# A change to a kernel

A Trainium2 kernel in raw Bass. Each change is traced through the code before it is run; then its result is given, and at the end why.

## The inputs

From the reference program:

~~~python
kernel_name = 'mk_seq_postln_d1_jaxref_r8_ddb7d6'
~~~

The reference program's inputs, by name, type and shape:

~~~text
L0_attn_x: float32 [2, 1024, 128]
L0_attn_norm_m_w: float32 [128]
L0_attn_in_proj_w: float32 [512, 128]
L0_attn_conv_w: float32 [256, 1, 4]
L0_attn_conv_b: float32 [256]
L0_attn_x_proj_w: float32 [33, 256]
L0_attn_dt_w: float32 [256, 1]
L0_attn_dt_b: float32 [256]
L0_attn_A_log: float32 [256, 16]
L0_attn_D_skip: float32 [256]
L0_attn_out_proj_w: float32 [128, 256]
L0_attn_norm_attn_w: float32 [128]
L0_attn_q_w: float32 [128, 128]
L0_attn_k_w: float32 [64, 128]
L0_attn_v_w: float32 [64, 128]
L0_attn_o_w: float32 [128, 128]
L0_attn_norm_ffn_w: float32 [128]
L0_attn_gate_w: float32 [341, 128]
L0_attn_up_w: float32 [341, 128]
L0_attn_down_w: float32 [128, 341]
L0_ffn_w1: float32 [128, 512]
L0_ffn_b1: float32 [512]
L0_ffn_w2: float32 [512, 128]
L0_ffn_b2: float32 [128]
~~~

## The kernel

This version passes the check below. Parts that the changes do not touch are left out, as marked.

~~~python
import concourse.bass as bass
from concourse import mybir
from contextlib import ExitStack
BATCH, SEQ, D = 2, 1024, 128
DI, NSTATE, DCONV = 256, 16, 4
HEADS, KV, HD = 4, 2, 32
FFN, MLP = 341, 512
CT = 512
NC = SEQ // CT
NH = DI // 128
NS, DS = 4, 32
NG, DG = NSTATE // NS, DI // DS
QT = SEQ // 128
FM = [128, 128, FFN - 256]
MM = MLP // 128
# ... lines 16 to 21 left out
def offsets(cols):
    at, out = 0, {}
# ... lines 24 to 27 left out
W_AT, W_ALL = offsets(W_COLS)
C_AT, C_ALL = offsets(C_COLS)
W_FIRST = W_AT["out"][0]
SIGNALS = {
    "a_ready": 1, "nega_ready": 1, "square_ready": 8, "meansq_ready": 8, "log_ready": 8, "rstd_ready": 8, "xn_ready": 2,
    "inproj_ready": 8, "tanh_ready": 8, "gated_ready": 8,
    "dtraw_ready": 2, "bcraw_ready": 2, "bc1_ready": 2, "bcrest_ready": 2, "bc2_ready": 2, "bcparts_ready": 2,
    "dtpre_ready": 4, "abs_ready": 2, "expabs_ready": 2, "log1p_ready": 2,
    "u_ready": 2, "resid_ready": 2, "relulog_ready": 2, "delta_ready": 2, "du0_ready": 1, "du1_ready": 1,
# ... lines 37 to 43 stand in the diff
    "maxrow_b_stored": 2, "scorest_ready": 48, "probs_ready": 48, "pv_ready": 12, "logden_ready": 2,
# ... lines 45 to 51 stand in the diff
def build(nc, x, wts, cst, convw, b2, out):
    fp32, bf16 = mybir.dt.float32, mybir.dt.bfloat16
    ALU, ACT, AX = mybir.AluOpType, mybir.ActivationFunctionType, mybir.AxisListType
    LN_EXP = "natural_log_exp_and_others"
    ctx = ExitStack()
    with ctx:
        def sb(name, shape, dt=fp32):
            return ctx.enter_context(nc.sbuf_tensor(name, shape, dt))
# ... lines 60 to 63 left out
        def W(name, a=0, b=None):
            at, n = W_AT[name]
            return w_sb[:, at + a:at + (n if b is None else b)]
# ... lines 67 to 73 stand in the diff
        wdt_sb = sb("wdt_sb", [128, NH, 128])
        wout_sb = sb("wout_sb", [128, NH, D])
        wq_sb = sb("wq_sb", [128, D])
        wk_sb = sb("wk_sb", [128, HEADS, HD])
        wv_sb = sb("wv_sb", [128, KV * HD])
# ... lines 79 to 88 left out
        x_sb = sb("x_sb", [128, SEQ])
# ... lines 90 to 102 left out
        NDEC, NDRV, NST, NHC = 6, 4, 12, 4
        decay_sb = sb("decay_sb", [128, NDEC, CT])
        drive_sb = sb("drive_sb", [128, NDRV, CT])
        state_sb = sb("state_sb", [128, NST, CT])
        hc_sb = sb("hc_sb", [128, NHC, CT])
        y_sb = dt_sb
# ... lines 109 to 115 left out
        h1_sb = zs_sb[:, 0, :, :].rearrange("p a t -> p (a t)")
        xn2_sb = e_sb[:, 0, :, :].rearrange("p a t -> p (a t)")
        attn_sb = l_sb[:, 1, :, :].rearrange("p a t -> p (a t)")
        vt_sb = sb("vt_sb", [128, QT, KV * HD])
        crep_b = crep_sb[:, :, :, :].rearrange("p c g t -> p (c g t)").bitcast(bf16)
        part_sb = [crep_b[:, 2 * SEQ * n:2 * SEQ * (n + 1)].rearrange("p (w t) -> p w t", w=2) for n in range(3)]
        rest_sb = drive_sb[:, :, :].rearrange("p (c w) t -> p c w t", c=NC)
        state_b = state_sb[:, :, :].rearrange("p a t -> p (a t)").bitcast(bf16)
        qstack = state_b[:, 0:2 * HEADS * SEQ].rearrange("p (m h t) -> p m h t", m=2, h=HEADS)
# ... lines 125 to 131 stand in the diff
        rden_sb = rstd_sb
        h2_sb = du_sb[:, 0, :, :].rearrange("p a t -> p (a t)")
        swi_sb = brep_sb[:, :, 0:3, :]
        s_sb = delta_sb[:, 0, :, :]
        ln1_sb = delta_sb[:, 1, :, :]
        gelu_sb = crep_sb
        stats_sb = sb("stats_sb", [128, QT, 6])
# ... lines 139 to 141 left out
        rs2_sb = sb("rs2_sb", [128, QT])
        ps = ctx.enter_context(nc.psum_tensor("ps", [128, 8 * CT], fp32))
        def bank(k, a=0, b=CT, rows=slice(0, 128)):
            return ps[rows, k * CT + a:k * CT + b]
        DU_BANK = [2, 6]
        XPROJ_BANK = [4, 6]
        B_BANK, C_BANK = [2, 0, 6, 6], [4, 4, 6, 6]
# ... lines 149 to 155 stand in the diff
        x_loaded = sem("x_loaded")
        out_free = sem("out_free")
        setup_dve = sem("setup_dve")
        setup_pool = sem("setup_pool")
        S = {name: sem(name) for name in SIGNALS}
        def twice(tile):
            return tile.rearrange("p (w t) -> p w t", w=1).to_broadcast([128, 2, CT])
        def turns(b):
            def wait(eng, name, k):
                eng.wait_ge(S[name], b * SIGNALS[name] + k)
            return wait
        def stack_target(u):
            c, m, pair = stack_unit(u)
            at = slice(c * CT, (c + 1) * CT)
            return kstack[0:96, m, :, at] if pair == 0 else qstack[0:96, m, 2 * pair - 2:2 * pair, at]
# ... lines 171 to 173 left out
        def _(sp):
            sp.dma_start(x_sb[:, :], x[:, 0:SEQ]).then_inc(x_loaded, 16)
            sp.dma_start(c_sb[:, :], cst).then_inc(consts_loaded, 16)
# ... lines 177 to 188 stand in the diff
        @block.gpsimd
        def _(pool):
            nc.gpsimd.memset(xn_sb[:, 0:DCONV - 1], 0.0)
            nc.gpsimd.memset(eps_sb[:, 0:1], EPS_RMS)
            nc.gpsimd.memset(eps_sb[:, 1:2], EPS_LN).then_inc(setup_pool, 1)
# ... lines 194 to 203 left out
            for n, scale in ((0, 0.5), (1, 1.0)):
                last = nc.gpsimd.tensor_scalar(selbc_sb[:, 16 * n:16 * n + 16, :],
                                               C("sum")[:, 16 * n:16 * n + 16].rearrange("p (n a) -> p n a", a=1)
                                               .to_broadcast([128, 16, 32]), scale, 1.0, ALU.mult, ALU.mult)
            last.then_inc(setup_pool, 1)
# ... lines 209 to 221 left out
            nc.gpsimd.tensor_copy(identb[:, :], C("ident"))
            nc.gpsimd.tensor_copy(maskb[:, :], C("mask")).then_inc(setup_pool, 1)
            with pool.Fori(0, BATCH) as b:
                wait = turns(b)
# ... lines 226 to 228 left out
                for k in range(32):
# ... lines 230 to 238 left out
                    nc.gpsimd.tensor_tensor(hc_sb[:, slot:slot + 2, :], state_sb[:, st:st + 2, :],
                                            twice(crep_sb[:, c, ng, :]), ALU.mult).then_inc(S["hc_ready"], 1)
                for c in range(NC):
                    at = slice(c * CT, (c + 1) * CT)
# ... lines 243 to 248 stand in the diff
            def squares(src, k):
                nc.scalar.activation(sq_sb[:, k % 2, :], src, ACT.Square).then_inc(S["square_ready"], 1)
            def rstd(wait, k, eps):
                wait(act, "meansq_ready", k + 1)
                nc.scalar.activation(log_sb[:, k % 2, :], bank(MEANSQ[k]), ACT.Ln,
                                     bias=eps_sb[:, eps:eps + 1]).then_inc(S["log_ready"], 1)
# ... lines 255 to 268 stand in the diff
                act.wait_ge(setup_dve, N_SETUP_DVE)
                def tanh_x(u):
                    wait(act, "inproj_ready", u + 1)
                    half = u % 2
                    nc.scalar.activation(v_sb[:, u, :], bank(IN_BANK[u]), ACT.Identity, bias=W("cb", half, half + 1))
# ... lines 274 to 279 left out
                def bc_part1(c):
                    wait(act, "bcraw_ready", c + 1)
                    nc.scalar.activation(bc1_sb[0:96, c, :], bank(XPROJ_BANK[c], rows=slice(0, 96)),
                                         ACT.Copy).then_inc(S["bc1_ready"], 1)
                def bc_part2(c):
                    wait(act, "bcrest_ready", c + 1)
                    nc.scalar.activation(bc2_sb[0:96, c, :], bcrest_sb[0:96, c, :],
                                         ACT.Copy).then_inc(S["bc2_ready"], 1)
# ... lines 288 to 322 left out
                act.wait_ge(out_free, 16 * b + 16)
                wait(act, "nega_ready", 1)
                for i in range(64):
# ... lines 326 to 331 left out
                    nc.scalar.activation(decay_sb[:, i % NDEC, :], bank(s), ACT.Exp,
                                         scale=nega_sb[:, col:col + 1]).then_inc(S["decay_ready"], 1)
# ... lines 334 to 340 left out
                        store_c1(3)
                    if i == 9:
# ... lines 343 to 368 stand in the diff
                                         banks(0, 2, rows=slice(96, 98)), ACT.Copy).then_inc(S["maxrow_a_stored"], 1)
                def exponential(v):
# ... lines 371 to 376 left out
                def inverse_sum(c):
                    wait(act, "pv_ready", 4 if c == 0 else 12)
                    nc.scalar.activation(log_sb[:, c, :], bank(7), ACT.Ln).then_inc(S["logden_ready"], 1)
# ... lines 380 to 390 left out
                for c in range(NC):
                    wait(act, "h2_ready", c + 1)
                    squares(h2_sb[:, c * CT:(c + 1) * CT], 4 + c)
                    rstd(wait, 4 + c, 0)
                act.preload_act_table_set("exp_and_others")
                for u in range(6):
                    rows = slice(0, FM[u % 3])
# ... lines 398 to 403 left out
                for c in range(NC):
                    wait(act, "centered_ready", c + 1)
                    squares(bank(4 + c), 6 + c)
                for c in range(NC):
                    rstd(wait, 6 + c, 1)
                for u in range(8):
                    m = u % MM
                    wait(act, "mlp_ready", u + 1)
# ... lines 412 to 417 stand in the diff
                wait(act, "logvar_ready", 1)
                nc.scalar.activation(rs2_sb[:, :], lv_sb[:, :], ACT.Exp,
                                     scale=-0.5).then_inc(S["rstd2_ready"], 1)
        @block.vector
        def _(dve):
            nc.vector.memset(kstack[96:98, 0, :, :], 1.0)
            dve.wait_ge(loaded, 32)
            nc.vector.tensor_scalar(win_sb[:, :], W("in"), W("nm"), None, ALU.mult).then_inc(setup_dve, 1)
            nc.vector.tensor_scalar(cbh_sb[:, :], W("cb"), 0.5, None, ALU.mult).then_inc(setup_dve, 1)
            dve.wait_ge(setup_dve, 2)
            for j in range(DCONV):
# ... lines 429 to 442 stand in the diff
                    nc.vector.scalar_tensor_tensor(out=xs_sb[:, u // 2, u % 2, :], in0=th_sb[:, u, :], scalar=1.0,
                                                   in1=v_sb[:, u, :], op0=ALU.add,
                                                   op1=ALU.mult).then_inc(S["gated_ready"], 1)
                def gate_z(u):
                    wait(dve, "tanh_ready", u + 1)
                    zs = zs_sb[:, u // 2 - 2, u % 2, :]
                    nc.vector.scalar_tensor_tensor(out=zs, in0=zs, scalar=1.0, in1=bank(IN_BANK[u]), op0=ALU.add,
                                                   op1=ALU.mult).then_inc(S["gated_ready"], 1)
                def dt(c):
                    wait(dve, "dtraw_ready", c + 1)
                    for h in range(NH):
                        nc.vector.tensor_scalar(dt_sb[:, c, h, :], bank(XPROJ_BANK[c] + 1), W("dtw", h, h + 1),
                                                W("dtb", h, h + 1), ALU.mult, ALU.add).then_inc(S["dtpre_ready"], 1)
                def bc_rest(c):
                    wait(dve, "bc1_ready", c + 1)
                    nc.vector.scalar_tensor_tensor(out=bcrest_sb[0:96, c, :], in0=bc1_sb[0:96, c, :],
                                                   scalar=C("less1")[0:96, :],
                                                   in1=bank(XPROJ_BANK[c], rows=slice(0, 96)), op0=ALU.mult,
                                                   op1=ALU.add).then_inc(S["bcrest_ready"], 1)
                def bc_parts(c):
                    wait(dve, "bc2_ready", c + 1)
                    nc.vector.scalar_tensor_tensor(out=bc_sb[0:96, c, :], in0=bc2_sb[0:96, c, :],
                                                   scalar=C("less2")[0:96, :], in1=bcrest_sb[0:96, c, :],
                                                   op0=ALU.mult, op1=ALU.add).then_inc(S["bcparts_ready"], 1)
                def store_c0(k):
                    wait(dve, "crep_ready", k + 1)
                    nc.vector.tensor_copy(crep_sb[:, 0, 2 * k:2 * k + 2, :],
                                          banks(C_BANK[k], 2)).then_inc(S["crep0_stored"], 1)
# ... lines 471 to 522 left out
                def finish_y(k):
                    h, c = k // NC, k % NC
                    wait(dve, "hc_summed", 32 * h + 8 * c + 24)
                    nc.vector.scalar_tensor_tensor(out=y_sb[:, c, h, :], in0=xs_sb[:, c, h, :],
                                                   scalar=dskh_sb[:, h:h + 1], in1=bank(4 + c), op0=ALU.mult,
                                                   op1=ALU.add).then_inc(S["yskip_ready"], 1)
                    wait(dve, "yskip_ready", k + 1)
                    nc.vector.tensor_tensor(y_sb[:, c, h, :], y_sb[:, c, h, :], zs_sb[:, c, h, :],
                                            ALU.mult).then_inc(S["y_ready"], 1)
                drive(0)
                for i in range(64):
# ... lines 534 to 536 left out
                    wait(dve, "decay_ready", i + 1)
                    if i % 2 == 0:
                        wait(dve, "drive_ready", i // 2 + 1)
# ... lines 540 to 545 left out
                    nc.vector.tensor_tensor_scan(state_sb[:, i % NST, :], decay_sb[:, i % NDEC, :],
                                                 drive_sb[:, i % NDRV, :], first,
                                                 ALU.mult, ALU.add).then_inc(S["state_ready"], 1)
# ... lines 549 to 551 left out
                        delta(1)
                    if i in (2, 8, 11):
# ... lines 554 to 582 stand in the diff
                    nc.vector.tensor_copy(maxpart_sb[:, c, :, 0], m).then_inc(S["maxpart_ready"], 1)
                    wait(dve, "maxpart_ready", 2 * c + 1)
# ... lines 585 to 587 left out
                    nc.vector.tensor_copy(qstack[96:98, 0, 2:4, c * CT:(c + 1) * CT],
                                          banks(2, 2, rows=slice(96, 98))).then_inc(S["maxrow_b_stored"], 1)
# ... lines 590 to 593 left out
                for n in range(QT * HEADS):
                    K = (n // HEADS + 1) * 128
# ... lines 596 to 601 stand in the diff
                weighted_values(1)
                for c in range(NC):
                    wait(dve, "oproj_ready", c + 1)
                    nc.vector.tensor_tensor(h2_sb[:, c * CT:(c + 1) * CT], h1_sb[:, c * CT:(c + 1) * CT], bank(c),
                                            ALU.add).then_inc(S["h2_ready"], 1)
                for c in range(NC):
                    wait(dve, "rstd_ready", 4 + c + 1)
                    nc.vector.tensor_tensor(xn2_sb[:, c * CT:(c + 1) * CT], h2_sb[:, c * CT:(c + 1) * CT],
                                            rstd_sb[:, c, :], ALU.mult).then_inc(S["xn3_ready"], 1)
                for u in range(6):
                    c, m = u // 3, u % 3
                    rows = slice(0, FM[m])
# ... lines 614 to 618 left out
                    nc.vector.tensor_tensor(swi_sb[rows, c, m, :], v_sb[rows, u % 4, :],
                                            bank(2 * (u % 2) + 1, rows=rows), ALU.mult).then_inc(S["swiglu_ready"], 1)
                for c in range(NC):
                    wait(dve, "down_ready", c + 1)
                    nc.vector.tensor_tensor(s_sb[:, c, :], h2_sb[:, c * CT:(c + 1) * CT], bank(6 + c),
                                            ALU.add).then_inc(S["h3_ready"], 1)
                    wait(dve, "h3_ready", c + 1)
                    nc.vector.tensor_tensor(s_sb[:, c, :], s_sb[:, c, :], x_sb[:, c * CT:(c + 1) * CT],
                                            ALU.add).then_inc(S["sum_ready"], 1)
                for c in range(NC):
                    wait(dve, "rstd_ready", 6 + c + 1)
                    nc.vector.tensor_tensor(ln1_sb[:, c, :], rstd_sb[:, c, :], bank(4 + c),
                                            ALU.mult).then_inc(S["ln1_ready"], 1)
                for t in range(QT):
                    wait(dve, "mlpout_ready", t // 4 + 1)
                    nc.vector.bn_stats(stats_sb[:, t, :], bank(6 + t // 4, (t % 4) * 128, (t % 4) * 128 + 128)
                                       ).then_inc(S["stats_ready"], 1)
                wait(dve, "stats_ready", QT)
# ... lines 637 to 642 stand in the diff
                for t in range(QT):
                    last = nc.vector.tensor_scalar(out_sb[:, t, :],
                                                   bank(6 + t // 4, (t % 4) * 128, (t % 4) * 128 + 128),
                                                   mv_sb[:, t, 0:1], rs2_sb[:, t:t + 1], ALU.subtract, ALU.mult)
                last.then_inc(S["out_ready"], 1)
        @block.tensor
        def _(pe):
            mm = nc.tensor.matmul
            def meansq(wait, k):
                wait(pe, "square_ready", k + 1)
# ... lines 653 to 663 stand in the diff
                    wait(pe, "xn_ready", c + 1)
                    if u == 4:
# ... lines 666 to 670 left out
                    if u < 4:
                        for j in range(DCONV):
                            last = mm(bank(IN_BANK[u]), wconv_sb[:, j, half * 128:(half + 1) * 128],
                                      xn_sb[:, c * CT + j:c * CT + j + CT], start=(j == 0), stop=(j == DCONV - 1))
                    else:
                        last = mm(bank(IN_BANK[u]), win_sb[:, DI + half * 128:DI + (half + 1) * 128],
                                  xn_sb[:, DCONV - 1 + c * CT:DCONV - 1 + (c + 1) * CT], start=True, stop=True)
                    last.then_inc(S["inproj_ready"], 1)
                def x_proj_dt(c):
                    wait(pe, "gated_ready", 2 * c + 2)
                    for h in range(NH):
                        last = mm(bank(XPROJ_BANK[c] + 1), wdt_sb[:, h, :], xs_sb[:, c, h, :], start=(h == 0),
                                  stop=(h == NH - 1))
                    last.then_inc(S["dtraw_ready"], 1)
                def x_proj_bc(c):
                    for h in range(NH):
                        last = mm(bank(XPROJ_BANK[c], rows=slice(0, 96)),
                                  wbc_sb[:, h, :, :].rearrange("p a n -> p (a n)"), xs_sb[:, c, h, :],
                                  start=(h == 0), stop=(h == NH - 1))
                    last.then_inc(S["bcraw_ready"], 1)
                def spread_b(k):
# ... lines 692 to 698 left out
                    for w in range(2):
                        n = 4 * (2 * (k % 2) + w)
                        last = mm(bank(B_BANK[k] + w), selbc_sb[0:96, n:n + 4, :].rearrange("p n r -> p (n r)"),
                                  bc_sb[0:96, c, :], start=True, stop=True)
                    last.then_inc(S["brep_ready"], 1)
                def spread_c(k):
# ... lines 705 to 711 left out
                    for w in range(2):
                        n = 16 + 4 * (2 * (k % 2) + w)
                        last = mm(bank(C_BANK[k] + w), selbc_sb[0:96, n:n + 4, :].rearrange("p n r -> p (n r)"),
                                  bc_sb[0:96, c, :], start=True, stop=True)
                    last.then_inc(S["crep_ready"], 1)
                for u in range(3):
                    in_proj(u)
                pe.wait_ge(setup_pool, 2)
# ... lines 720 to 728 left out
                def spread(q, k, src, ready):
                    pr, c, _, _ = scan_tile(8 * q)
                    for s in range(2):
                        h, j = (2 * pr + s) // 4, (2 * pr + s) % 4
# ... lines 733 to 738 stand in the diff
                wait(pe, "du0_ready", 1)
                spread(0, DU_BANK[0], du_sb, "durep_ready")
# ... lines 741 to 750 left out
                for i in range(64):
# ... lines 752 to 755 left out
                    if i == 2:
                        wait(pe, "decay_ready", 8)
                        spread(1, 0, delta_sb, "drep_ready")
                    if i == 4:
# ... lines 760 to 765 stand in the diff
                        wait(pe, "drive_ready", 4 * q)
                        spread(q + 1, DU_BANK[(q + 1) % 2], du_sb, "durep_ready")
                    if i % 8 == 0 and 1 < q < 8:
                        wait(pe, "decay_ready", 8 * q)
                        spread(q, 0, delta_sb, "drep_ready")
                    if pr == 2 and ng == 0 and s == 0:
                        wait(pe, "yskip_ready", c + 1)
# ... lines 773 to 812 stand in the diff
                        mm(bank(scores_bank(n) + k0 // CT, 0, k1 - k0), qstack[0:96, 0, h, i * 128:(i + 1) * 128],
                           kstack[0:96, 0, h // 2, k0:k1], start=True, stop=(k1 < K))
                    mm(bank(scores_bank(n) + k0 // CT, k1 - k0 - 128, k1 - k0), identb[:, :], maskb[:, :],
                       start=False, stop=True).then_inc(S["scores_ready"], 1)
                def max_rows(c):
                    wait(pe, "maxpart_ready", 2 * c + 2)
                    for h in range(HEADS):
                        for i in range(4):
                            last = mm(bank(h, i * 128, (i + 1) * 128, rows=slice(96, 98)),
                                      maxpart_sb[:, c, i * HEADS + h, :], identb[:, :], start=True, stop=True)
                    last.then_inc(S["maxrow_ready"], 1)
                def scores_t(v):
                    c, j, h, q0 = st_unit(v)
                    if v in (0, 16):
# ... lines 827 to 832 stand in the diff
                        wait(pe, "probs_ready", v - 5)
                    elif v >= 20:
                        wait(pe, "probs_ready", 16)
                    o = bank(st_bank(v), q0, CT)
                    at = slice(c * CT + q0, (c + 1) * CT)
                    mm(o, kstack[0:98, 0, h // 2, j * 128:(j + 1) * 128], qstack[0:98, 0, h, at], start=True,
                       stop=False)
                    last = mm(o, kstack[0:96, 1, h // 2, j * 128:(j + 1) * 128], qstack[0:96, 1, h, at], start=False,
                              stop=(j < 4 * c))
                    if j >= 4 * c:
                        last = mm(bank(st_bank(v), q0, q0 + 128), maskb[:, :], identb[:, :], start=False, stop=True)
                    last.then_inc(S["scorest_ready"], 1)
                def weighted(g):
# ... lines 846 to 849 left out
                    for k in (6, 7):
                        for h in range(HEADS):
                            kv = h // (HEADS // KV)
                            last = mm(bank(k, q0, CT, rows=slice(32 * h, 32 * h + 32)),
                                      vt_sb[:, j, kv * HD:(kv + 1) * HD] if k == 6 else C("ones")[:, 0:32],
                                      pt_sb[:, g % 2, h, q0:CT], start=(j == 0), stop=(j == 4 * c + 3))
                    last.then_inc(S["pv_ready"], 1)
                def stack(u):
# ... lines 858 to 865 stand in the diff
                        row = 64 * e if pair == 0 else 64 * (pair - 1) + 32 * e
                        rows = slice(row, row + 32)
                        for g, n in enumerate(parts[m]):
                            last = mm(bank(4 + 2 * (u % 2) + e, rows=slice(32 * g, 32 * g + 32)), identb[:, rows],
                                      part_sb[n][:, which, c * CT:(c + 1) * CT], start=True, stop=True)
# ... lines 871 to 880 stand in the diff
                    scores_t(v)
# ... lines 882 to 895 left out
                for c in range(NC):
                    meansq(wait, 4 + c)
                for u in range(6):
                    c, m = u // 3, u % 3
                    rows = slice(0, FM[m])
# ... lines 901 to 908 left out
                for c in range(NC):
                    for m in range(3):
                        wait(pe, "swiglu_ready", 3 * c + m + 1)
                        last = mm(bank(6 + c), wdown_sb[0:FM[m], m, :], swi_sb[0:FM[m], c, m, :], start=(m == 0),
                                  stop=(m == 2))
                    last.then_inc(S["down_ready"], 1)
                for c in range(NC):
                    wait(pe, "sum_ready", c + 1)
                    mm(bank(4 + c), C("center"), s_sb[:, c, :], start=True,
                       stop=True).then_inc(S["centered_ready"], 1)
                for c in range(NC):
                    meansq(wait, 6 + c)
                for u in range(8):
                    c, m = u // MM, u % MM
                    wait(pe, "ln1_ready", c + 1)
                    if u >= 4:
                        wait(pe, "gelu_ready", u - 3)
# ... lines 926 to 939 stand in the diff
def stack_unit(u):
    return u // 6, u // 3 % 2, u % 3
def stack_reader(u):
    return "stack_b_stored" if u == 1 else "stack_a_stored"
# ... lines 944 to 949 stand in the diff
def st_unit(v):
    c, g = (0, v // 4) if v < 16 else (1, v // 4 - 4)
    return c, g, v % 4, max(0, (g - 4 * c) * 128)
def kernel(**inputs):
    import numpy as np
# ... lines 955 to 975 left out
    consts = {
        "ident": eye, "center": eye - np.float32(1 / 128), "mean": np.full((128, 128), 1 / 128, np.float32),
        "selD": (p % 32 == q % 32).astype(np.float32),
        "sum": (p % 32 == np.arange(32)[None, :]).astype(np.float32),
        "mask": np.where(q > p, np.float32(-1e30), np.float32(0)),
        "ones": np.ones((128, 128), np.float32),
        "less1": -(p // 32 >= 1).astype(np.float32), "less2": -(p // 32 >= 2).astype(np.float32),
    }
# ... lines 984 to 990 stand in the diff
    out = nc.dram_tensor("out", (128, BATCH * QT, D), mybir.dt.float32, kind="ExternalOutput").ap()
    build(nc, *args, out)
    r = run_bass_kernel_spmd(nc, [arrays], core_ids=[0])
    return np.ascontiguousarray(r.results[0]["out"].transpose(1, 0, 2)).reshape(BATCH, SEQ, D)
~~~

## The check

Each version is built for the chip and then run in the instruction-level simulator with its race detector on. The run must end, and the outputs must be finite and agree with the reference within bounds. A version can fail by a data race, a semaphore race, a deadlock, NaN or inf, wrong values, a read of memory that it has not written, or a refusal by the build. The simulator fills memory that was never written with NaN and refuses most reads of bytes that still belong to an earlier tile.

## Change 1, to the kernel above

~~~diff
--- before.py
+++ after.py
@@ -37,7 +37,7 @@
     "brep_ready": 4, "crep_ready": 4, "brep_stored": 4, "crep0_stored": 2, "crep1_stored": 2,
     "drep_ready": 8, "durep_ready": 8, "decay_ready": 64, "drive_ready": 32, "state_ready": 64,
     "hc_ready": 32, "hc_summed": 64, "yskip_ready": 4, "y_ready": 4,
-    "outproj_ready": 2, "h1_ready": 2, "xn2_ready": 2, "qk_ready": 2, "v_ready": 2, "v_stored": 2,
+    "outproj_ready": 2, "h1_ready": 2, "xn2_ready": 2, "qk_ready": 2, "v_ready": 1, "v_stored": 1,
     "part1_ready": 2, "rest1_ready": 2, "part2_ready": 2, "part3_ready": 2,
     "stack_ready": 12, "stack_a_stored": 11, "stack_b_stored": 1,
     "scores_ready": 32, "max_ready": 32, "maxpart_ready": 4, "maxrow_ready": 2, "maxrow_a_stored": 2,
@@ -45,7 +45,7 @@
     "rden_ready": 2, "attn_stored": 2,
     "oproj_ready": 2, "h2_ready": 2, "xn3_ready": 2,
     "gateup_ready": 6, "gtanh_ready": 6, "gsilu_ready": 6, "swiglu_ready": 6,
-    "down_ready": 2, "h3_ready": 2, "sum_ready": 2, "centered_ready": 2, "ln1_ready": 2,
+    "down_ready": 2, "h3_ready": 2, "sum_ready": 2, "centered_ready": 2, "ln1_ready": 2, "ln1bias_ready": 2,
     "mlp_ready": 8, "gelu_ready": 8, "mlpout_ready": 2, "stats_ready": 8, "meanvar_ready": 8,
     "logvar_ready": 1, "rstd2_ready": 1, "out_ready": 1,
 }
@@ -67,7 +67,7 @@
         def C(name):
             at, n = C_AT[name]
             return c_sb[:, at:at + n]
-        b2_sb = sb("b2_sb", [1, D])
+        b2_sb = sb("b2_sb", [D, 1])
         win_sb = sb("win_sb", [128, 2 * DI])
         wconv_sb = sb("wconv_sb", [128, DCONV, DI])
         wbc_sb = sb("wbc_sb", [128, NH, 3, 32])
@@ -125,7 +125,8 @@
         kstack = sb("kstack", [128, 2, KV, SEQ], bf16)
         Q_PARTS = [(0, 0, 1), (1, 0, 2)]
         K_PARTS = [(0, 1, 0), (1, 2, 0)]
-        sq_sb, log_sb = decay_sb[:, 4:6, :], hc_sb[:, 0:2, :]
+        sq_sb = sb("sq_sb", [128, 2, CT])
+        log_sb = sb("log_sb", [128, 2, CT])
         pt_sb = brep_sb[:, :, :, :]
         negmax_sb = sb("negmax_sb", [128, QT * HEADS])
         maxpart_sb = sb("maxpart_sb", [128, NC, 16, 2], bf16)
@@ -149,7 +150,7 @@
         IN_BANK = [0, 1, 2, 3, 2, 5, 5, 5]
         def banks(k, n, rows=slice(0, 128)):
             return ps[rows, k * CT:(k + n) * CT].rearrange("p (w t) -> p w t", w=n)
-        MEANSQ = [4, 5, 6, 7, 6, 7, 6, 7]
+        MEANSQ = [4, 5, 4, 2, 6, 7, 6, 7, 4, 5]
         loaded = sem("loaded")
         rest_loaded = sem("rest_loaded")
         consts_loaded = sem("consts_loaded")
@@ -177,12 +178,12 @@
             sp.dma_start(w_sb[:, 0:W_FIRST], wts[:, 0:W_FIRST]).then_inc(loaded, 16)
             sp.dma_start(convw_sb[:, :, :].rearrange("p j d -> p (j d)"),
                          convw.to_broadcast([128, DCONV * DI])).then_inc(loaded, 16)
+            sp.dma_start(b2_sb[:, :], b2).then_inc(out_free, 16)
             sp.dma_start(w_sb[:, W_FIRST:], wts[:, W_FIRST:]).then_inc(rest_loaded, 16)
-            sp.dma_start(b2_sb[:, :], b2).then_inc(out_free, 16)
             for b in range(BATCH):
-                if b + 1 < BATCH:
-                    sp.wait_ge(S["sum_ready"], NC * (b + 1))
-                    sp.dma_start(x_sb[:, :], x[:, (b + 1) * SEQ:(b + 2) * SEQ]).then_inc(x_loaded, 16)
+                n = (b + 1) % BATCH
+                sp.wait_ge(S["sum_ready"], NC * (b + 1))
+                sp.dma_start(x_sb[:, :], x[:, n * SEQ:(n + 1) * SEQ]).then_inc(x_loaded, 16)
                 sp.wait_ge(S["out_ready"], b + 1)
                 sp.dma_start(out[:, b * QT:(b + 1) * QT, :], out_sb[:, :, :]).then_inc(out_free, 16)
             sp.wait_ge(out_free, 16 + 16 * BATCH)
@@ -243,6 +244,10 @@
                     wait(pool, "part2_ready", c + 1)
                     nc.gpsimd.tensor_tensor(part_sb[2][:, :, at], rest_sb[:, c, :, :], part_sb[1][:, :, at],
                                             ALU.subtract).then_inc(S["part3_ready"], 1)
+                for c in range(NC):
+                    wait(pool, "ln1_ready", c + 1)
+                    nc.gpsimd.tensor_tensor(s_sb[:, c, :], ln1_sb[:, c, :], b2_sb[:, :].to_broadcast([128, CT]),
+                                            ALU.add).then_inc(S["ln1bias_ready"], 1)
         @block.scalar
         def _(act):
             act.wait_ge(setup_pool, 1)
@@ -255,14 +260,16 @@
                 wait(act, "log_ready", k + 1)
                 nc.scalar.activation(rstd_sb[:, k % 2, :], log_sb[:, k % 2, :], ACT.Exp,
                                      scale=-0.5).then_inc(S["rstd_ready"], 1)
+            def first_norm(wait, x_loads, k):
+                act.wait_ge(x_loaded, x_loads)
+                for c in range(NC):
+                    squares(x_sb[:, c * CT:(c + 1) * CT], k + c)
+                for c in range(NC):
+                    rstd(wait, k + c, 0)
+            act.preload_act_table_set(LN_EXP)
+            first_norm(turns(0), 16, 0)
             with act.Fori(0, BATCH) as b:
                 wait = turns(b)
-                act.preload_act_table_set(LN_EXP)
-                act.wait_ge(x_loaded, 16 * b + 16)
-                for c in range(NC):
-                    squares(x_sb[:, c * CT:(c + 1) * CT], c)
-                for c in range(NC):
-                    rstd(wait, c, 0)
                 act.wait_ge(loaded, 32)
                 nc.scalar.activation(a_sb[:, :], W("alog"), ACT.Exp).then_inc(S["a_ready"], 1)
                 act.preload_act_table_set("exp_and_others")
@@ -343,26 +350,35 @@
                         tanh_z(6)
                     if i == 12:
                         tanh_z(7)
-                act.preload_act_table_set(LN_EXP)
-                for c in range(NC):
-                    wait(act, "h1_ready", c + 1)
-                    squares(h1_sb[:, c * CT:(c + 1) * CT], 2 + c)
-                    rstd(wait, 2 + c, 0)
-                for c in range(NC):
-                    at = slice(c * CT, (c + 1) * CT)
+                        act.preload_act_table_set(LN_EXP)
+                def part1(c):
                     wait(act, "qk_ready", c + 1)
-                    nc.scalar.activation(part_sb[0][:, :, at], banks(2 * c, 2),
+                    nc.scalar.activation(part_sb[0][:, :, c * CT:(c + 1) * CT], banks(2 * c, 2),
                                          ACT.Copy).then_inc(S["part1_ready"], 1)
-                for c in range(NC):
-                    at = slice(c * CT, (c + 1) * CT)
+                def part2(c):
                     wait(act, "rest1_ready", c + 1)
-                    nc.scalar.activation(part_sb[1][:, :, at], rest_sb[:, c, :, :],
+                    nc.scalar.activation(part_sb[1][:, :, c * CT:(c + 1) * CT], rest_sb[:, c, :, :],
                                          ACT.Copy).then_inc(S["part2_ready"], 1)
-                for u in range(12):
-                    if stack_reader(u) == "stack_a_stored":
-                        wait(act, "stack_ready", u + 1)
-                        nc.scalar.activation(stack_target(u), banks(4 + 2 * (u % 2), 2, rows=slice(0, 96)),
-                                             ACT.Copy).then_inc(S["stack_a_stored"], 1)
+                def store_stack(u):
+                    wait(act, "stack_ready", u + 1)
+                    nc.scalar.activation(stack_target(u), banks(4 + 2 * (u % 2), 2, rows=slice(0, 96)),
+                                         ACT.Copy).then_inc(S["stack_a_stored"], 1)
+                wait(act, "h1_ready", 1)
+                squares(h1_sb[:, 0:CT], 2)
+                rstd(wait, 2, 0)
+                part1(0)
+                wait(act, "h1_ready", 2)
+                squares(h1_sb[:, CT:], 3)
+                part2(0)
+                rstd(wait, 3, 0)
+                store_stack(0)
+                store_stack(2)
+                part1(1)
+                store_stack(3)
+                store_stack(4)
+                part2(1)
+                for u in range(5, 12):
+                    store_stack(u)
                 def max_rows(c):
                     wait(act, "maxrow_ready", c + 1)
                     nc.scalar.activation(qstack[96:98, 0, 0:2, c * CT:(c + 1) * CT],
@@ -412,6 +428,7 @@
                     nc.scalar.activation(gelu_sb[:, u // MM, m, :], bank(u % 4), ACT.Gelu,
                                          bias=W("b1", m, m + 1)).then_inc(S["gelu_ready"], 1)
                 act.preload_act_table_set(LN_EXP)
+                first_norm(wait, 16 * b + 32, 8)
                 wait(act, "meanvar_ready", 8)
                 nc.scalar.activation(lv_sb[:, :], mv_sb[:, :, 1], ACT.Ln,
                                      bias=eps_sb[:, 1:2]).then_inc(S["logvar_ready"], 1)
@@ -429,14 +446,16 @@
                 last = nc.vector.tensor_tensor(wconv_sb[:, j, :], win_sb[:, 0:DI], convw_sb[:, j, :], ALU.mult)
             last.then_inc(setup_dve, 1)
             assert N_SETUP_DVE == 3
-            with dve.Fori(0, BATCH) as b:
-                wait = turns(b)
-                dve.wait_ge(x_loaded, 16 * b + 16)
-                for c in range(NC):
-                    wait(dve, "rstd_ready", c + 1)
+            def first_norm(wait, x_loads, k):
+                dve.wait_ge(x_loaded, x_loads)
+                for c in range(NC):
+                    wait(dve, "rstd_ready", k + c + 1)
                     nc.vector.tensor_tensor(xn_sb[:, DCONV - 1 + c * CT:DCONV - 1 + (c + 1) * CT],
                                             x_sb[:, c * CT:(c + 1) * CT], rstd_sb[:, c, :],
                                             ALU.mult).then_inc(S["xn_ready"], 1)
+            first_norm(turns(0), 16, 0)
+            with dve.Fori(0, BATCH) as b:
+                wait = turns(b)
                 dve.wait_ge(setup_pool, 2)
                 def gate_x(u):
                     wait(dve, "tanh_ready", u + 1)
@@ -554,29 +573,28 @@
                         gate_z(5 + (2, 8, 11).index(i))
                     if i in (29, 37, 61):
                         finish_y((29, 37, 61).index(i))
-                finish_y(3)
-                for c in range(NC):
+                def add_mamba(c):
                     wait(dve, "outproj_ready", c + 1)
-                    nc.vector.tensor_tensor(h1_sb[:, c * CT:(c + 1) * CT], x_sb[:, c * CT:(c + 1) * CT], bank(c),
+                    nc.vector.tensor_tensor(h1_sb[:, c * CT:(c + 1) * CT], x_sb[:, c * CT:(c + 1) * CT], bank(2 + c),
                                             ALU.add).then_inc(S["h1_ready"], 1)
-                for c in range(NC):
+                def attention_norm(c):
                     wait(dve, "rstd_ready", 2 + c + 1)
                     nc.vector.tensor_tensor(xn2_sb[:, c * CT:(c + 1) * CT], h1_sb[:, c * CT:(c + 1) * CT],
                                             rstd_sb[:, c, :], ALU.mult).then_inc(S["xn2_ready"], 1)
-                for c in range(NC):
-                    wait(dve, "v_ready", c + 1)
-                    nc.vector.tensor_copy(vt_sb[:, 4 * c:4 * c + 4, :].rearrange("p a n -> p (a n)"),
-                                          bank(4 + c, 0, 256)).then_inc(S["v_stored"], 1)
-                for c in range(NC):
-                    at = slice(c * CT, (c + 1) * CT)
+                def rest(c):
                     wait(dve, "part1_ready", c + 1)
-                    nc.vector.tensor_tensor(rest_sb[:, c, :, :], banks(2 * c, 2), part_sb[0][:, :, at],
+                    nc.vector.tensor_tensor(rest_sb[:, c, :, :], banks(2 * c, 2),
+                                            part_sb[0][:, :, c * CT:(c + 1) * CT],
                                             ALU.subtract).then_inc(S["rest1_ready"], 1)
-                for u in range(12):
-                    if stack_reader(u) == "stack_b_stored":
-                        wait(dve, "stack_ready", u + 1)
-                        nc.vector.tensor_copy(stack_target(u), banks(4 + 2 * (u % 2), 2, rows=slice(0, 96))
-                                              ).then_inc(S["stack_b_stored"], 1)
+                add_mamba(0)
+                finish_y(3)
+                attention_norm(0)
+                add_mamba(1)
+                rest(0)
+                attention_norm(1)
+                wait(dve, "stack_ready", 2)
+                nc.vector.tensor_copy(stack_target(1), banks(6, 2, rows=slice(0, 96))
+                                      ).then_inc(S["stack_b_stored"], 1)
                 def max_parts(c):
                     m = negmax_sb[:, 16 * c:16 * c + 16]
                     wait(dve, "max_ready", 16 * c + 16)
@@ -596,6 +614,12 @@
                     wait(dve, "scores_ready", n + 1)
                     nc.vector.tensor_reduce(negmax_sb[:, n:n + 1], ps[:, scores_bank(n) * CT:scores_bank(n) * CT + K], AX.X,
                                             ALU.max, negate=True).then_inc(S["max_ready"], 1)
+                    if n == 3:
+                        rest(1)
+                    if n == 14:
+                        wait(dve, "v_ready", 1)
+                        nc.vector.tensor_copy(vt_sb[:, :, :].rearrange("p a n -> p (a n)"),
+                                              bank(4)).then_inc(S["v_stored"], 1)
                     if n % 16 == 15:
                         max_parts(n // 16)
                 weighted_values(0)
@@ -637,6 +661,7 @@
                 nc.vector.memset(spare_sb[:, :], 0.0)
                 for t in range(QT):
                     nc.vector.bn_aggr(mv_sb[:, t, :], stats_sb[:, t, :]).then_inc(S["meanvar_ready"], 1)
+                first_norm(wait, 16 * b + 32, 8)
                 wait(dve, "rstd2_ready", 1)
                 wait(dve, "meanvar_ready", 8)
                 dve.wait_ge(out_free, 16 * b + 16)
@@ -653,11 +678,10 @@
                 mm(bank(MEANSQ[k]), C("mean"), sq_sb[:, k % 2, :], start=True,
                    stop=True).then_inc(S["meansq_ready"], 1)
             pe.wait_ge(consts_loaded, 16)
-            pe.wait_ge(out_free, 16)
+            for c in range(NC):
+                meansq(turns(0), c)
             with pe.Fori(0, BATCH) as b:
                 wait = turns(b)
-                for c in range(NC):
-                    meansq(wait, c)
                 pe.wait_ge(setup_dve, N_SETUP_DVE)
                 def in_proj(u):
                     c, half = u // 2 % 2, u % 2
@@ -733,6 +757,28 @@
                         rows = slice(32 * j, 32 * j + 32)
                         last = mm(bank(k + s), C("selD")[rows, :], src[rows, c, h, :], start=True, stop=True)
                     last.then_inc(S[ready], 1)
+                def out_proj(c):
+                    if c == 0:
+                        pe.wait_ge(setup_pool, 3)
+                        wait(pe, "drive_ready", 28)
+                    wait(pe, "y_ready", NC + c + 1)
+                    for h in range(NH):
+                        last = mm(bank(2 + c), wout_sb[:, h, :], y_sb[:, c, h, :], start=(h == 0), stop=(h == NH - 1))
+                    last.then_inc(S["outproj_ready"], 1)
+                def qk(c):
+                    if c == 0:
+                        wait(pe, "decay_ready", 64)
+                    wait(pe, "xn2_ready", c + 1)
+                    xn2 = xn2_sb[:, c * CT:(c + 1) * CT]
+                    mm(bank(2 * c), wq_sb[:, :], xn2, start=True, stop=True)
+                    mm(bank(2 * c + 1), wk_sb[:, :, :].rearrange("p a n -> p (a n)"), xn2, start=True,
+                       stop=True).then_inc(S["qk_ready"], 1)
+                def values():
+                    wait(pe, "stack_a_stored", stack_reads(10))
+                    for t in range(QT):
+                        last = mm(bank(4, 64 * t, 64 * t + 64), xn2_sb[:, t * 128:(t + 1) * 128], wv_sb[:, :],
+                                  start=True, stop=True)
+                    last.then_inc(S["v_ready"], 1)
                 wait(pe, "delta_ready", 1)
                 wait(pe, "brep_stored", 2)
                 spread(0, 0, delta_sb, "drep_ready")
@@ -760,6 +806,10 @@
                         in_proj(6)
                     if i == 6:
                         in_proj(7)
+                    if i == 60:
+                        out_proj(0)
+                    if i == 62:
+                        meansq(wait, 2)
                     if i == 8:
                         wait(pe, "gated_ready", 8)
                     if i % 8 == 4 and q < 7:
@@ -773,40 +823,24 @@
                     wait(pe, "hc_ready", i // 2 + 1)
                     mm(bank(4 + c, rows=slice(32 * j, 32 * j + 32)), C("sum"), hc_sb[:, i % NHC, :],
                        start=(ng == 0), stop=(ng == NG - 1)).then_inc(S["hc_summed"], 1)
-                pe.wait_ge(setup_pool, 3)
-                for c in range(NC):
-                    wait(pe, "y_ready", NC + c + 1)
-                    for h in range(NH):
-                        last = mm(bank(c), wout_sb[:, h, :], y_sb[:, c, h, :], start=(h == 0), stop=(h == NH - 1))
-                    last.then_inc(S["outproj_ready"], 1)
-                for c in range(NC):
-                    meansq(wait, 2 + c)
-                for c in range(NC):
-                    wait(pe, "xn2_ready", c + 1)
-                    xn2 = xn2_sb[:, c * CT:(c + 1) * CT]
-                    wait(pe, "h1_ready", 2)
-                    mm(bank(2 * c), wq_sb[:, :], xn2, start=True, stop=True)
-                    mm(bank(2 * c + 1), wk_sb[:, :, :].rearrange("p a n -> p (a n)"), xn2, start=True,
-                       stop=True).then_inc(S["qk_ready"], 1)
-                    for t in range(4):
-                        last = mm(bank(4 + c, 64 * t, 64 * t + 64), xn2[:, t * 128:(t + 1) * 128], wv_sb[:, :],
-                                  start=True, stop=True)
-                    last.then_inc(S["v_ready"], 1)
+                qk(0)
+                out_proj(1)
+                meansq(wait, 3)
                 def scores(n):
                     i, h = n // HEADS, n % HEADS
                     K = (i + 1) * 128
                     if n == 0:
                         wait(pe, "stack_a_stored", stack_reads(2))
                         wait(pe, "stack_b_stored", 1)
-                    if n == 2:
+                    if n == 6:
                         wait(pe, "rest1_ready", NC)
                     if n == 16:
                         wait(pe, "stack_a_stored", stack_reads(8))
                         wait(pe, "maxrow_a_stored", 1)
                         wait(pe, "maxrow_b_stored", 1)
-                    elif 4 <= n < 16:
+                    elif 8 <= n < 16:
                         wait(pe, "max_ready", n - 3)
-                    elif n >= 18:
+                    elif 2 <= n < 6 or n >= 18:
                         wait(pe, "max_ready", n - 1)
                     for k0 in range(0, K, CT):
                         k1 = min(k0 + CT, K)
@@ -827,6 +861,7 @@
                         wait(pe, "maxrow_a_stored", c + 1)
                         wait(pe, "maxrow_b_stored", c + 1)
                         wait(pe, "stack_a_stored", stack_reads(6 * c + 5))
+                        wait(pe, "v_stored", 1)
                     if 2 <= v < 16:
                         wait(pe, "probs_ready", v - 1)
                     elif v >= 22:
@@ -858,8 +893,6 @@
                     c, m, pair = stack_unit(u)
                     which, parts = (1, K_PARTS) if pair == 0 else (0, Q_PARTS)
                     wait(pe, "part3_ready" if m else "part2_ready", c + 1)
-                    if u == 0:
-                        wait(pe, "v_stored", NC)
                     if u >= 2:
                         wait(pe, stack_reader(u - 2), stack_reads(u - 2))
                     for e in range(2):
@@ -871,10 +904,13 @@
                     last.then_inc(S["stack_ready"], 1)
                 for u in range(3):
                     stack(u)
+                qk(1)
                 for n in range(16):
                     scores(n)
                     if 3 <= n < 12:
                         stack(n)
+                    if n == 12:
+                        values()
                 max_rows(0)
                 for v in range(16):
                     scores(16 + v)
@@ -926,14 +962,16 @@
                     mm(bank(u % 4), W("w1", m * 128, (m + 1) * 128), ln1_sb[:, c, :], start=True,
                        stop=True).then_inc(S["mlp_ready"], 1)
                 for c in range(NC):
+                    meansq(wait, 8 + c)
+                for c in range(NC):
                     wait(pe, "gelu_ready", MM * (c + 1))
+                    wait(pe, "ln1bias_ready", c + 1)
                     for t in range(4):
                         o = bank(6 + c, t * 128, (t + 1) * 128)
-                        mm(o, ln1_sb[:, c, t * 128:(t + 1) * 128], C("ident"), start=True, stop=False)
-                        mm(o, C("ones")[0:1, :], b2_sb[:, :], start=False, stop=False)
                         for m in range(MM):
-                            last = mm(o, gelu_sb[:, c, m, t * 128:(t + 1) * 128], W("w2", m * 128, (m + 1) * 128),
-                                      start=False, stop=(m == MM - 1))
+                            mm(o, gelu_sb[:, c, m, t * 128:(t + 1) * 128], W("w2", m * 128, (m + 1) * 128),
+                               start=(m == 0), stop=False)
+                        last = mm(o, s_sb[:, c, t * 128:(t + 1) * 128], C("ident"), start=False, stop=True)
                     last.then_inc(S["mlpout_ready"], 1)
 def scan_tile(i):
     return i // 16, (i // 8) % 2, (i // 2) % 4, i % 2
@@ -944,6 +982,8 @@
 def stack_reads(u):
     return sum(stack_reader(v) == stack_reader(u) for v in range(u + 1))
 def scores_bank(n):
+    if n < 4:
+        return n % 2
     return n % 4 if n < 16 else 2 * (n % 2)
 def st_bank(v):
     return 4 + v % 2 if v < 16 else (v - 16) % 6
@@ -984,7 +1024,7 @@
     cst = np.ascontiguousarray(np.concatenate([consts[k] for k in C_COLS], axis=1).astype(np.float32))
     arrays = {
         "x": np.ascontiguousarray(f["attn_x"].reshape(BATCH * SEQ, D).T), "wts": wts, "cst": cst,
-        "convw": np.ascontiguousarray(f["attn_conv_w"][:, 0, :].T.reshape(1, -1)), "b2": f["ffn_b2"].reshape(1, D),
+        "convw": np.ascontiguousarray(f["attn_conv_w"][:, 0, :].T.reshape(1, -1)), "b2": f["ffn_b2"].reshape(D, 1),
     }
     nc = bacc.Bacc("TRN2", target_bir_lowering=False, num_devices=1)
     args = [nc.dram_tensor(n, a.shape, mybir.dt.float32, kind="ExternalInput").ap() for n, a in arrays.items()]
~~~

### Trace

1. Hunks in order.
 - `SIGNALS`: `v_ready` and `v_stored` drop to 1; `ln1bias_ready` 2 is new.
 - `b2_sb` becomes [128,1]. `sq_sb` and `log_sb` get buffers of their own (4 KiB each) instead of aliasing decay and hc.
 - `MEANSQ` gets ten entries. SP loads b2 earlier and reloads `x_sb` in every batch.
 - Pool writes `ln1_sb + b2` into `s_sb`.
 - ACT, DVE and PE move the first norm in front of the loop and to each batch's end (k=8,9).
 - ACT and DVE reorder the attention front end.
 - PE: `out_proj` uses banks 2,3, `qk` is split, `values()` uses bank 4, `scores_bank` changes for n<4, and the bias matmul goes.
 - `b2` becomes (128,1) on the host.

2. Counts. Does moving two norms across the loop break `b * SIGNALS[name] + k`? The prologue gives `square_ready` 2, and each batch gives k=2..9, eight more. At batch 0, k=2 waits for 3, and k=8 waits for 9 after 2+6=8 earlier increments. At batch 1, k=2 waits for 11 with 10 present. `meansq_ready`, `log_ready` and `rstd_ready` count alike. `xn_ready` has 2 from the prologue, used by batch 0; batch 0's end makes 4, and batch 1 waits for 3 and 4. The counts agree.

3. x reload. SP waits `sum_ready` 2, then 4. `x_loaded` goes 16, 32, 48, and `16 * b + 32` asks for 32 and 48. Reads of the old x by squares, `xn`, `add_mamba` and the sum all precede `sum_ready`. The last batch reloads x[0] (`n=0`), which is in bounds; its norm is computed and unused. No two `x_loaded` DMAs are in flight together.

4. b2. PE's `out_free` wait is gone; who orders Pool's read? `act.wait_ge(out_free, 16 * b + 16)` stands in the ACT loop before rstd 6, which DVE awaits before `ln1_ready`, which Pool awaits. Store 0 is issued after `out_ready`, hence after b2 landed, so `out_free` is not ambiguous. Pool's operands are all SBUF. D is the partition dim of `ln1_sb`, so [128,1] broadcast along t is the right bias.

5. Does Pool overwrite `s_sb` too early? PE's centring read precedes `centered_ready`, ACT's squares, rstd and `ln1_ready`. PE waits `ln1bias_ready` before reading it with `C("ident")`. The output group starts at `m == 0` and the identity matmul stops it. The sum is W2·gelu + ln1 + b2, as before. The next batch's delta write by DVE follows `mlpout_ready`.

6. Batch end. Banks 4,5 for k=8,9: centring output there was read by ACT squares and DVE ln1; PE has waited `ln1_ready` 2. `rstd_sb` reuse is ordered by the same wait. `sq_sb[0]` was read by meansq 6, which ACT awaited. Cycle? ACT squares x after gelu 7, PE does meansq 8,9 then mlpout, DVE does stats and then awaits rstd 9,10, which ACT issues before `meanvar_ready`. No cycle. Next batch, `in_proj` waits `xn_ready`, after Ln read the banks; x_proj into banks 4..7 waits `gated_ready`, behind DVE's output reads, and the Trainium skill gives VectorE as strict FIFO. The table is LN_EXP at the loop's back edge, which serves the `alog` Exp.

7. `out_proj(0)` at i=60. Bank 2 held durep of q=6; `drive_ready` 28 covers i up to 55, and q=7 uses banks 6,7. `y_ready` 3 means `finish_y(2)`, placed at DVE i=61, needing `hc_summed` 56. Can DVE reach i=61 with PE stopped at 60? State 61 reuses slot 1, last state 49, Pool k=24; with four hc slots that needs sums near 46, while 60 exist. q=7's spreads were issued at i=44 and 48. It proceeds.

8. `meansq(wait, 2)` at i=62, bank 4. The c=0 sum in bank 4 was read by `finish_y(2)`, covered by `y_ready` 3; matmuls 62 and 63 go to bank 5. `square_ready` 3 needs ACT past its 64 decays and `h1_ready` 1. DVE's `add_mamba(0)` is before `finish_y(3)`, which alone needs sum 64, so there is no cycle. Does h1 overwrite a live zs? `h1_sb[:, 0:CT]` is zs c=0,h=0; `finish_y(3)` reads zs c=1,h=1.

9. After the scan. `qk(0)` waits `decay_ready` 64 for banks 0,1. ACT `part1(0)`, DVE `rest(0)`, ACT `part2(0)` follow; `out_proj(1)` uses bank 3, meansq 3 uses bank 2, whose h1 read precedes `xn2_ready` 1. ACT squares 3 precede `part2(0)`, and DVE does `add_mamba(1)` before `rest(0)`, so both sides move. `attention_norm` reads h1 written on DVE without its own wait, but rstd 3 and 4 come from ACT after `h1_ready` 1 and 2. `part_sb` overlays crep; PE's wait on all 32 `hc_ready` precedes `qk_ready`.

10. Stacks. u=0 takes banks 4,5 after Ln k=2 and `y_ready` 4; u=1 takes banks 6,7 after all drives. Dropping the `v_stored` wait is sound, as V is not yet there. ACT stores 0,2,3.. in order, matching `stack_reads`. `qk(1)` into banks 2,3 waits `xn2_ready` 2, after Ln k=3 and `add_mamba(1)`.

11. Scores. n=0..3 use banks 0,1,0,1; n=2 waits max 1, n=4 waits max 3, n=5 waits max 4. n=6,7 take banks 2,3 after `rest1_ready` 2. n=8 waits max 5, its bank's last reader being n=4. `rest(1)` after reduction 3 waits `part1_ready` 2; ACT reaches it after store 2, all before PE's n=6. `stack(6)` waits `part2_ready` 2, reached after store 4 and `rest(1)`. No cycle.

12. `values()` after scores 12 waits ten stack_a stores, so u=10's banks 4,5 are read. Eight 64-column outputs fill 512 columns, and DVE copies `bank(4)` to vt [128,8,64] in the same layout at n=14. `scores_t(0)` waits `v_stored` 1 before writing bank 4, and weighted follows it. `xn2_sb` is next written for the FFN. Closed by `wait(pe, "v_stored", 1)`.

13. LN_EXP is preloaded after `tanh_z(7)`; decays at i>12 are Exp, which the set has. Space grows about 7.7 KiB net; the total cannot be formed because allocations are left out.

14. Weighing. No printed access is unordered, no wait is out of reach, and the arithmetic is kept. The riskiest new access is meansq 2 into bank 4 during the scan, closed by `wait(pe, "y_ready", NC + c + 1)` at i=60. The unseen SBUF total remains the main doubt. The forecast is a pass.

Verdict before the run: it passes the check (chance of passing: 86 in 100).

### Result

The version passed the check.

## Why change 1 passed

A near version failed with a data race:

~~~text
PsumBankConflict: PSUM bank conflict (core 0): PE WRITE(ps) and the earlier Activation READ(ps) both use PSUM bank 5, partitions 0-31, and nothing orders them: the earlier instruction is Activation instruction #106 and engine PE is only synchronized with Activation instructions through #105.
Prior Instruction I-668 : ACT Activation wait:S[meansq_ready]>=R[Activation_tmp_335] out=[dt.float32@log_sb_set+512:[[1024, 128], [1, 512]]] in=[dt.float32@ps_set+2560:[[4096, 128], [1, 512]], dt.float32@eps_sb_set:[[2, 128], [1, 1]], 1, 0] func=ActivationFunctionType.Ln  update:S[log_ready]++1
[cut]
~~~

From that version to this one:

~~~diff
--- before.py
+++ after.py
@@ -151,5 +151,5 @@
         def banks(k, n, rows=slice(0, 128)):
             return ps[rows, k * CT:(k + n) * CT].rearrange("p (w t) -> p w t", w=n)
-        MEANSQ = [4, 5, 4, 5, 6, 7, 6, 7, 4, 5]
+        MEANSQ = [4, 5, 4, 2, 6, 7, 6, 7, 4, 5]
         loaded = sem("loaded")
         rest_loaded = sem("rest_loaded")
~~~

The place most easily broken is the bank of `meansq(wait, 3)`. In the near version `MEANSQ[3]` is 5, so Ln k=3 reads bank 5. ACT issues `part2(0)` before `rstd(wait, 3, 0)`, so `part2_ready` 1 says nothing about that Ln.

PE then runs `stack(0)`, which waits only `part2_ready` 1 and writes banks 4 and 5, the second from `e` = 1. The message fits: the Ln reads `ps_set+2560`, which is 5·512, and writes `log_sb_set+512`, which is an odd k. PE is synchronized through #105, likely `part2(0)`, while the Ln is #106. The writer is not named; the first `stack` matmul into bank 5, rows 0-31, is the likely one.

With `MEANSQ[3]` = 2 the next writer of bank 2 is `qk(1)`, after `wait(pe, "xn2_ready", c + 1)` with c = 1. That count comes from `attention_norm(1)`, which waits rstd 4, which follows Ln k=3. The earlier reader of bank 2, `add_mamba(0)`, precedes `xn2_ready` 1, which `qk(0)` awaits before `meansq(wait, 3)`.

The deciding rule is in the message, and the Trainium skill's PSUM page agrees: two engines must be ordered on one bank and quadrant.

On a chip. No chip run of this version is shown, and a pass in the simulator leaves that open.

The trace in hindsight. The forecast was right. Step 10 decided it: `stack(0)` takes banks 4 and 5 after Ln k=2 and `y_ready` 4, and "`qk(1)` into banks 2,3 waits `xn2_ready` 2, after Ln k=3". Step 9 closed the earlier side of bank 2. Step 14 named `meansq` 2 as the riskiest access; the near run points to `meansq` 3.

Step 13 is false: "Space grows about 7.7 KiB net". The two new buffers add 8192 bytes and `b2_sb` goes from 512 to 4 bytes per partition, so the growth is about 7.5 KiB. The pass settles that step's open doubt about the SBUF total, which rested on left-out allocations.

To carry over. When a change interleaves stages on one engine and moves a PSUM result to another bank, list the next writer of that bank and check that the semaphore it awaits is incremented by the last reader itself, by a later compute instruction or drain in that reader's queue, or by another engine that has waited for such an increment, not by an instruction issued before it.
